# A change to a kernel

A Trainium2 kernel in raw Bass. Each change is traced through the code before it is run; then its result is given, and at the end why.

## The inputs

The reference program's inputs, by name, type and shape:

~~~text
L0_attn_a_x: float32 [8, 256, 128]
L0_attn_a_Wq: float32 [128, 128]
L0_attn_a_Wk: float32 [128, 128]
L0_attn_a_Wv: float32 [128, 128]
L0_attn_a_Wo: float32 [128, 128]
L0_attn_b_w_qkv: float32 [128, 3072]
L0_attn_b_w_out: float32 [1024, 128]
L0_ffn_gate_w: float32 [8, 128]
L0_ffn_gate_b: float32 [8]
L0_ffn_w1: float32 [8, 256, 128]
L0_ffn_b1: float32 [8, 256]
L0_ffn_w3: float32 [8, 256, 128]
L0_ffn_b3: float32 [8, 256]
L0_ffn_w2: float32 [8, 128, 128]
L0_ffn_b2: float32 [8, 128]
L0_ffn_sw1: float32 [256, 128]
L0_ffn_sb1: float32 [256]
L0_ffn_sw3: float32 [256, 128]
L0_ffn_sb3: float32 [256]
L0_ffn_sw2: float32 [128, 128]
L0_ffn_sb2: float32 [128]
L1_attn_a_W_Q: float32 [128, 128]
L1_attn_a_W_K: float32 [128, 128]
L1_attn_a_W_V: float32 [128, 128]
L1_attn_a_W_O: float32 [128, 128]
L1_attn_b_W_up: float32 [128, 256]
L1_attn_b_b_up: float32 [256]
L1_attn_b_conv_w: float32 [128, 3]
L1_attn_b_conv_b: float32 [128]
L1_attn_b_W_delta: float32 [128, 128]
L1_attn_b_b_delta: float32 [128]
L1_attn_b_W_B: float32 [128, 64]
L1_attn_b_b_B: float32 [64]
L1_attn_b_W_C: float32 [128, 64]
L1_attn_b_b_C: float32 [64]
L1_attn_b_A_log: float32 [128, 64]
L1_attn_b_D_skip: float32 [128]
L1_attn_b_W_down: float32 [128, 128]
L1_attn_b_b_down: float32 [128]
L1_ffn_gate_w: float32 [32, 128]
L1_ffn_w_gate_up: float32 [32, 128, 128]
L1_ffn_w_down: float32 [32, 64, 128]
L1_ffn_shared_w_gate_up: float32 [128, 128]
L1_ffn_shared_w_down: float32 [64, 128]
~~~

## The kernel

This version passes the check below. Parts that the changes do not touch are left out, as marked.

~~~python
from contextlib import ExitStack
import concourse.bass as bass
from concourse import mybir
LAYERS = 8
PASSES = 4
ALU = mybir.AluOpType
ACT = mybir.ActivationFunctionType
AX_X = mybir.AxisListType.X
F32 = mybir.dt.float32
BF16 = mybir.dt.bfloat16
F32R = mybir.dt.float32r
P = 128
T = 512
NT = T // P
L = 256
NB = T // L
H = 16
DA = 8
DB = 64
E0, K0 = 8, 2
E1, K1 = 32, 4
# ... lines 22 to 27 left out
    for name, width in parts:
# ... lines 29 to 53 left out
class Core:
    def __init__(self, nc, ctx, const_in, half_in, weights_in, up_in):
        self.nc, self.ctx = nc, ctx
        self.const_in, self.half_in, self.weights_in, self.up_in = const_in, half_in, weights_in, up_in
        self.const_at, self.half_at, self.group_at = tables()
        sb = self.sb
        self.const = sb("const", [P, self.const_at[1]])
        self.half = sb("half", [P, self.half_at[1]], BF16)
        self.weights = {g: sb(f"weights{g}", [P, self.group_at[g][1]]) for g in (3, 4, 5)}
        self.up_at = up_tables()
        self.up_high, self.up_low, self.up_whole = {}, {}, {}
# ... lines 65 to 69 left out
        self.base = sb("base", [P, 2, E1])
        self.banks = ctx.enter_context(nc.psum_tensor("banks", [P, 8, 512], F32))
        self.bank = [self.banks[:, i, :] for i in range(8)]
        self.tokens = [ctx.enter_context(nc.semaphore(f"tokens{p}")) for p in range(PASSES)]
        self.half_loaded = ctx.enter_context(nc.semaphore("half_loaded"))
        self.loaded_first = ctx.enter_context(nc.semaphore("loaded_first"))
        self.loaded = ctx.enter_context(nc.semaphore("loaded"))
        self.w_loaded = [ctx.enter_context(nc.semaphore(f"w_loaded{g}")) for g in range(6)]
        self.up_loaded = [ctx.enter_context(nc.semaphore(f"up_loaded{n}")) for n in range(2)]
# ... lines 79 to 82 left out
    def sb(self, name, shape, dt=F32):
        return self.ctx.enter_context(self.nc.sbuf_tensor(name, shape, dt, side="left"))
    def hold_weights(self, ctx, groups):
        for g in groups:
            self.weights[g] = ctx.enter_context(
                self.nc.sbuf_tensor(f"weights{g}", [P, self.group_at[g][1]], F32, side="left"))
    def hold_up(self, ctx, n):
# ... lines 90 to 95 stand in the diff
    def room(self, number):
        home, side = ExitStack(), ("right", "left")[number % 2]
        def sb(name, shape, dt=F32):
            return home.enter_context(self.nc.sbuf_tensor(f"{name}_{number}", shape, dt, side=side))
        return home, sb
    def table(self, act, name):
        if self.table_set != name:
            act.preload_act_table_set(name)
            self.table_set = name
    def load_tables(self, sp):
        rest = self.const_at[0]["cosq"][0]
        sp.dma_start(self.weights[0][:], self.weights_in[0]).then_inc(self.w_loaded[0], 16)
        sp.dma_start(self.const[:, rest:], self.const_in[:, rest:]).then_inc(self.loaded, 16)
        sp.dma_start(self.up_whole[0][:], self.up_in[0]).then_inc(self.up_loaded[0], 16)
        sp.dma_start(self.half[:], self.half_in).then_inc(self.half_loaded, 16)
        for g in range(1, 6):
            sp.dma_start(self.weights[g][:], self.weights_in[g]).then_inc(self.w_loaded[g], 16)
    def c(self, name):
        at, width = self.const_at[0][name]
        return self.const[:, at:at + width]
    def h(self, name):
        at, width = self.half_at[0][name]
        return self.half[:, at:at + width]
    def w(self, g, name):
        at, width = self.group_at[g][0][name]
        return self.weights[g][:, at:at + width]
    def up_parts(self, n, name):
        at, width = self.up_at[n][0][name]
        return self.up_high[n][:, at:at + width], self.up_low[n][:, at:at + width]
    def semaphores(self, layer, names):
        self.generations.pop(0).close()
        self.generations.append(self.ctx.enter_context(ExitStack()))
        self.opened += 1
        return {n: self.generations[-1].enter_context(self.nc.semaphore(f"{layer}{self.opened}_{n}")) for n in names}
# ... lines 130 to 146 left out
        def link(ins):
            self.count += 1
            ins.then_inc(self.sem, 1)
            engine.wait_ge(self.sem, self.count)
        return link
class Following:
    def __init__(self, piece, engine, nxt, host):
        self.piece, self.engine, self.done = piece, engine, 0
        self.count = nxt.pieces if nxt else 0
        self.upto = nxt.within[host] if nxt else []
    def slot(self, n):
        while self.done < self.count and self.done < self.upto[n]:
            self.piece(self.engine, 0, self.done)
            self.done += 1
    def rest(self):
# ... lines 162 to 171 left out
def keep_clock(k, pe, n, bank=5):
    for _ in range(n):
        pe.matmul(k.bank[bank][:], k.h("identb"), k.half[:, 0:512], start=True, stop=True)
def turn_in(k, x_in, nxt):
# ... lines 176 to 178 left out
    with ExitStack() as ctx:
        tok = ctx.enter_context(nc.sbuf_tensor("tok_in", [P, PASSES, NT, P], F32, side="left"))
        block = ctx.enter_context(nc.Block(no_gpsimd_drain=True))
# ... lines 182 to 226 left out
def turn_out(k, x_out):
    nc = k.nc
    s = k.semaphores("turn_out", ["turned", "copied", "stored"])
    with ExitStack() as ctx:
        tok = ctx.enter_context(nc.sbuf_tensor("tok_out", [P, PASSES, NT, P], F32, side="left"))
        block = ctx.enter_context(nc.Block(no_gpsimd_drain=True))
# ... lines 233 to 255 left out
PREP = ["n_cent", "n_sq", "n_copy", "n_var", "n_ln", "n_rstd", "n_out", "x_high", "x_low"]
# ... lines 257 to 263 left out
def prepare_scalar(k, act, s, p, n):
    if n == 0:
# ... lines 266 to 269 left out
        act.activation(k.xc[:], k.bank[7][:], ACT.Copy).then_inc(s["n_copy"], 1)
    if n == 1:
        act.wait_ge(s["n_var"], p + 1)
        k.table(act, "natural_log_exp_and_others")
        act.activation(k.sq[:], k.bank[7][:], ACT.Ln, bias=k.c("eps")).then_inc(s["n_ln"], 1)
        act.wait_ge(s["n_ln"], p + 1)
        act.activation(k.sq[:], k.sq[:], ACT.Exp, scale=-0.5).then_inc(s["n_rstd"], 1)
def prepare_gpsimd(k, pool, s, p):
    pool.wait_ge(s["n_rstd"], p + 1)
    pool.tensor_tensor(k.xn[:, p % 2, :], k.xc[:], k.sq[:], ALU.mult).then_inc(s["n_out"], 1)
def cut_scalar(k, act, s, p, x_high):
    act.wait_ge(s["n_out"], p + 1)
    act.activation(x_high[:, p % 2, :], k.xn[:, p % 2, :], ACT.Copy).then_inc(s["x_high"], 1)
# ... lines 283 to 286 left out
ROUTE = ["logits", "r_diff", "r_exp", "r_mask", "r_count", "r_split", "r_turned", "r_rows"]
# ... lines 288 to 302 left out
def route_turn(k, pe, s, p, split):
    pe.wait_ge(s["r_split"], p + 1)
    rows = split.shape[2]
# ... lines 306 to 312 left out
def route_vector(k, dve, s, link, buf, p, n, experts, choices, bias, seg, cap):
    E = experts
# ... lines 315 to 319 left out
    cw = buf["cw"][:, :, 0:E]
    W = buf["cw"].shape[2]
# ... lines 322 to 361 left out
        link(dve.tensor_copy(part(0), buf["cw"][:]))
        link(dve.tensor_tensor(buf["rest"][:], buf["cw"][:], part(0), ALU.subtract))
        link(dve.tensor_copy(part(1), buf["rest"][:]))
        link(dve.tensor_tensor(buf["rest"][:], buf["rest"][:], part(1), ALU.subtract))
        dve.tensor_copy(part(2), buf["rest"][:]).then_inc(s["r_split"], 1)
    if n == 5:
        dve.wait_ge(s["r_turned"], p + 1)
        rows = 3 * W
        dve.tensor_copy(buf["rows"][0:rows, p % 2, :], k.bank[7][:].bitcast(BF16)[0:rows, 0:T]) \
# ... lines 371 to 376 left out
    buf["cw"], buf["rest"] = sb("r_cw", [P, NT, width]), sb("r_rest", [P, NT, width])
    buf["split"] = sb("r_split", [P, NT, 3 * width], BF16)
    buf["rows"] = sb("r_rows", [P, 2, T], BF16)
# ... lines 380 to 382 left out
def linear_attention(k, number):
    nc = k.nc
    G, N = 0, DA
    ALL = PASSES * N
    width, step = k.up_at[0][1], 4 * P
    cuts = [slice(at, at + step) for at in range(0, width, step)]
# ... lines 389 to 391 left out
    links = Chain(s["links"])
    home, sb = k.room(number)
    q, qn, kk = sb("lin_q", [P, T]), sb("lin_qn", [P, 2, T]), sb("lin_k", [P, 2, T])
    q_low, k_low = sb("lin_q_low", [P, T]), sb("lin_k_low", [P, T])
    ksum, prod, inv = sb("lin_ksum", [P, T]), sb("lin_prod", [P, T]), sb("lin_inv", [P, T])
# ... lines 397 to 421 left out
        link = links.on(act)
# ... lines 423 to 437 left out
    def gpsimd(pool, p, n):
        if n == 1:
            prepare_gpsimd(k, pool, s, p)
        if n == 4:
            pool.wait_ge(s["ksum"], p + 1)
            pool.tensor_tensor(prod[:], ksum[:], q[:], ALU.mult).then_inc(s["prod"], 1)
        if n == 6:
            pool.wait_ge(s["inv"], p + 1)
            pool.tensor_tensor(qn[:, p % 2, :], q[:], inv[:], ALU.mult).then_inc(s["qn"], 1)
# ... lines 447 to 473 left out
    def programs(nxt, block, kv, state, weighted):
# ... lines 475 to 521 left out
        def _(pool):
            follow = Following(nxt.gpsimd, pool, nxt, "lin")
            for g in range(ALL):
# ... lines 525 to 536 left out
                if e in (2, 5, 7) and p < 3:
                    i = 3 * p + (2, 5, 7).index(e)
                    pool.wait_ge(s["up_high"], i + 1)
                    pool.tensor_tensor(k.up_low[0][:, cuts[i]], k.up_whole[0][:, cuts[i]],
                                       k.up_high[0][:, cuts[i]].bitcast(F32), ALU.subtract).then_inc(s["up_low"], 1)
            follow.rest()
        @block.vector
        def _(dve):
            follow = Following(nxt.vector, dve, nxt, "lin")
            def residual(p):
                dve.wait_ge(s["y"], N * (p + 1))
                dve.tensor_tensor(k.x[:, p, :], k.x[:, p, :], k.bank[6][:], ALU.add).then_inc(s["done"], 1)
            for g in range(ALL):
                p, e = g // N, g % N
                dve.wait_ge(s["v"], g + 1)
                dve.tensor_tensor(kv[:, g % 2, :], k.bank[g % 2][:], kk[:, p % 2, :], ALU.mult).then_inc(s["kv"], 1)
# ... lines 553 to 566 left out
def biased_ffn(k, number):
    nc = k.nc
    G, N, W = 1, E0 + 1, E0 + 1
    CW = (4, 6)
    ALL = PASSES * N
    s = k.semaphores("ffn0", ["dve", "h", "cw", "h1", "h3", "gate", "linear", "tanh", "act", "down",
                              "cw_turned", "cw_rows", "summed", "done"] + PREP + ROUTE)
    w = lambda name: k.w(G, name)
    links = Chain(s["dve"])
    home, sb = k.room(number)
# ... lines 577 to 579 left out
    def tensor(pe, p, n):
        if n == 0:
            if p == 0:
                pe.wait_ge(k.loaded, 16)
                pe.wait_ge(k.half_loaded, 16)
                pe.wait_ge(k.w_loaded[G], 16)
# ... lines 586 to 599 left out
    def scalar(act, p, n):
# ... lines 601 to 608 left out
        if n == 8:
            act.wait_ge(s["cw_turned"], p + 1)
            act.activation(cwr[0:W, p % 2, :], k.bank[7][0:W, :], ACT.Copy).then_inc(s["cw_rows"], 1)
    def gpsimd(pool, p, n):
        if n == 2:
            prepare_gpsimd(k, pool, s, p)
    def vector(dve, p, n):
        link = links.on(dve)
        if n == 0 and p == 0:
            dve.wait_ge(k.w_loaded[G], 16)
# ... lines 619 to 626 left out
    def run(nxt):
        s1 = [sb(f"ffn0_s1{c}", [P, 2, T]) for c in "gl"]
        hg, hl = sb("ffn0_hg", [P, 2, T]), sb("ffn0_hl", [P, 2, T])
        th = sb("ffn0_th", [P, 2, T])
        p1 = sb("ffn0_p1", [P, T])
# ... lines 632 to 634 left out
    def programs(nxt, block, s1, hg, hl, th, p1, a):
# ... lines 636 to 639 left out
        def _(pe):
# ... lines 641 to 657 left out
            def spread_weights(g):
# ... lines 659 to 663 left out
                pe.matmul(k.bank[CW[g % 2]][:], k.h("sel0")[0:3 * W, e * P:(e + 1) * P], buf["rows"][0:3 * W, p % 2, :],
                          start=True, stop=True).then_inc(s["cw"], 1)
            def down(g):
                p, e = g // N, g % N
                pe.wait_ge(s["act"], g + 1)
                if e == 0 and p >= 1:
                    pe.wait_ge(s["done"], p)
                pe.matmul(k.bank[5][:], w(f"w2{e}"), a[:, g % 2, :], start=(e == 0), stop=False) \
                    .then_inc(s["down"], 1)
                if e == N - 1:
                    pe.wait_ge(s["cw_rows"], p + 1)
                    pe.matmul(k.bank[5][:], w("b2")[0:W, :], cwr[0:W, p % 2, :], start=False, stop=True) \
                        .then_inc(s["summed"], 1)
# ... lines 677 to 690 left out
        def _(act):
            follow = Following(nxt.scalar, act, nxt, "ffn0")
            act.wait_ge(k.w_loaded[G], 16)
            k.table(act, "exp_and_others")
            def first(g, c):
# ... lines 696 to 699 left out
                act.activation(s1[c][:, g % 2, :], k.bank[2 * c][:], ACT.Identity,
                               bias=w("b1" + "gl"[c])[:, e:e + 1]).then_inc(s["h1"], 1)
            first(0, 0)
            first(0, 1)
            for g in range(ALL):
# ... lines 705 to 707 left out
                act.wait_ge(s["gate"], g + 1)
                if g >= 2:
                    act.wait_ge(s["act"], g - 1)
                act.activation(th[:, g % 2, :], hg[:, g % 2, :], ACT.Tanh, scale=ALPHA / 2).then_inc(s["tanh"], 1)
# ... lines 712 to 719 left out
        def _(pool):
            follow = Following(nxt.gpsimd, pool, nxt, "ffn0")
            for g in range(ALL):
                pool.wait_ge(s["h3"], 2 * g + 1)
                pool.tensor_scalar(hg[:, g % 2, :], hg[:, g % 2, :], LIMIT, -BIG, ALU.min, ALU.max) \
                    .then_inc(s["gate"], 1)
# ... lines 726 to 734 left out
        def _(dve):
            link = links.on(dve)
            follow = Following(nxt.vector, dve, nxt, "ffn0")
            def hidden(g):
                e = g % N
                for c, h in enumerate((hg, hl)):
                    dve.wait_ge(s["h1"], 2 * g + c + 1)
                    dve.wait_ge(s["h"], 4 * g + 2 * c + 2)
                    dve.scalar_tensor_tensor(h[:, g % 2, :], k.bank[2 * c + 1][:], w("b3" + "gl"[c])[:, e:e + 1],
                                             s1[c][:, g % 2, :], ALU.add, ALU.mult).then_inc(s["h3"], 1)
            def residual(p):
                dve.wait_ge(s["summed"], p + 1)
                dve.tensor_tensor(k.x[:, p, :], k.x[:, p, :], k.bank[5][:], ALU.add).then_inc(s["done"], 1)
            hidden(0)
            hidden(1)
            for g in range(ALL):
                dve.wait_ge(s["tanh"], g + 1)
                link(dve.scalar_tensor_tensor(p1[:], th[:, g % 2, :], 1.0, hg[:, g % 2, :], ALU.add, ALU.mult))
                dve.wait_ge(s["linear"], g + 1)
                link(dve.scalar_tensor_tensor(p1[:], hl[:, g % 2, :], 1.0, p1[:], ALU.add, ALU.mult))
                if g + 2 < ALL:
                    hidden(g + 2)
                dve.wait_ge(s["cw"], g + 1)
                if g >= 2:
                    dve.wait_ge(s["down"], g - 1)
                dve.tensor_tensor(a[:, g % 2, :], p1[:], k.bank[CW[g % 2]][:], ALU.mult).then_inc(s["act"], 1)
                dve.wait_ge(s["act"], g + 1)
                if g >= N and g % N == 0:
                    residual(g // N - 1)
                if g // N + 1 < PASSES:
                    vector(dve, g // N + 1, g % N)
                else:
                    follow.slot(g % N)
            residual(PASSES - 1)
            follow.rest()
    return Stage(s, home, N, {"lin": (1, 2, 3, 4, 5, 6, 7, 9), "wide": (0,) * 7 + (1, 3, 3, 3, 4, 4, 5, 7, 8)},
                 tensor, scalar, gpsimd, vector, run, prepared)
def rotary_attention(k, number):
    nc = k.nc
    G = 3
    NS = 4 * 2 * NB
    ALL = PASSES * NS
    RING, DEEP = 3, 3
# ... lines 778 to 784 stand in the diff
    table = lambda name: spread(k.c(name), [P, NB, L], 1)
    two = lambda ap: ap.rearrange("p (b t) -> p b t", b=NB)
    home, sb = k.room(number)
    vm = sb("rot_v_by_head", [P, 2, NT, H, 4 * DA])
    q, kk, km = sb("rot_q", [P, 2, T]), sb("rot_k", [P, T]), sb("rot_km", [P, 2, 4, T])
    t1, t2 = sb("rot_t1", [P, T]), sb("rot_t2", [P, T])
    def tensor(pe, p, n):
        if n == 6:
            if p == 0:
                pe.wait_ge(k.loaded, 16)
                pe.wait_ge(k.w_loaded[G], 16)
            if p >= 1:
                pe.wait_ge(s["vm"], p)
            if p >= 2:
                pe.wait_ge(s["done"], p - 1)
# ... lines 800 to 829 left out
    def gpsimd(pool, p, n):
        if n == 5 and p == 0:
            pool.memset(vm[:], 0.0).then_inc(s["cleared"], 1)
        if n == 8:
            prepare_gpsimd(k, pool, s, p)
        if n == 10:
            pool.wait_ge(s["roped"], 4 * p + 2)
            pool.tensor_tensor(q[:, p % 2, :], t1[:], t2[:], ALU.add).then_inc(s["q"], 1)
        if n == 12:
            pool.wait_ge(s["roped"], 4 * p + 4)
            pool.tensor_tensor(kk[:], t1[:], t2[:], ALU.add).then_inc(s["k"], 1)
            pool.wait_ge(s["k"], p + 1)
            for c in range(4):
                pool.tensor_scalar(km[:, p % 2, c, :], kk[:], k.c("rows")[:, c:c + 1], 1.0, ALU.mult, ALU.mult) \
                    .then_inc(s["km"], 1)
    def vector(dve, p, n):
        if 9 <= n < 13:
# ... lines 847 to 852 left out
            dve.tensor_tensor(two((t1, t2)[c % 2][:]), two(k.bank[7]), table(("cosq", "sinq", "cosk", "sink")[c]),
                              ALU.mult).then_inc(s["roped"], 1)
    def run(nxt):
        pin = sb("rot_pin", [P, RING, 2, 3 * P])
        pt = sb("rot_pt", [P, 2, 2, 3 * P])
        low = sb("rot_low", [P, RING, 2, 2])
        den, inv = sb("rot_den", [P, 2, NT, H]), sb("rot_inv", [P, NT, H])
        wide = sb("rot_wide", [P, NT, H, DA])
        shares, ot = sb("rot_shares", [P, T]), sb("rot_ot", [P, T])
# ... lines 862 to 864 left out
    def programs(nxt, block, pin, pt, low, den, inv, wide, shares, ot):
# ... lines 866 to 870 left out
        def _(pe):
            follow = Following(nxt.tensor, pe, nxt, "rot")
            def ahead(p, n):
# ... lines 874 to 876 left out
                if n == 6:
                    pe.wait_ge(s["vm"], PASSES)
                    pe.wait_ge(s["done"], PASSES - 1)
# ... lines 880 to 908 left out
            def weigh(i):
# ... lines 910 to 912 left out
                if i % NS == 0 and p >= 1:
                    pe.wait_ge(s["ot"], p)
# ... lines 915 to 922 left out
            def turn_shares(p):
                pe.wait_ge(s["wide"], p + 1)
# ... lines 925 to 931 left out
                ins.then_inc(s["wide_t"], 1)
            def output(p):
                pe.wait_ge(s["ot"], p + 1)
                pe.wait_ge(s["shares"], p + 1)
                pe.matmul(k.bank[7][:], w("wo"), ot[:], start=True, stop=True).then_inc(s["y"], 1)
            for i in range(ALL + DEEP):
                p, slot = i // NS, i % NS
# ... lines 939 to 944 left out
                if i < ALL:
                    ahead(p + 1, slot)
# ... lines 947 to 951 left out
            keep_clock(k, pe, WARM["residual"], bank=3)
        @block.scalar
        def _(act):
            follow = Following(nxt.scalar, act, nxt, "rot")
            def shared(p):
                act.wait_ge(s["wide_t"], p + 1)
                act.activation(shares[:], k.bank[7][:], ACT.Copy).then_inc(s["shares"], 1)
            for i in range(ALL):
                p, b, c, jj = stage(i)
                act.wait_ge(s["max"], i + 1)
                if i >= RING:
                    act.wait_ge(s["turned"], i - RING + 1)
                if i % NS == 0 and p >= 2:
                    act.wait_ge(s["inv"], p - 1)
                for m in range(2):
                    for t in range(2):
                        head = 4 * (2 * jj + m) + c
                        ins = act.activation(pin[:, i % RING, m, tiles[t]], k.bank[2 * (i % 2) + m][:, tiles[t]], ACT.Exp,
                                             bias=low[:, i % RING, t, m:m + 1],
# ... lines 971 to 974 left out
                if p + 1 < PASSES:
                    scalar(act, p + 1, i % NS)
                else:
                    follow.slot(i % NS)
            follow.rest()
            shared(PASSES - 1)
        @block.gpsimd
# ... lines 982 to 987 stand in the diff
            for p in range(PASSES):
                if p >= 1:
                    for n in range(NS):
                        gpsimd(pool, p, n)
                if p >= 1:
                    widen(p - 1)
                for i in (2 * p, 2 * p + 1):
                    cols = cuts[i]
                    pool.tensor_copy(k.up_high[1][:, cols], k.up_whole[1][:, cols]).then_inc(s["up_high"], 1)
# ... lines 997 to 1002 stand in the diff
        def _(dve):
            follow = Following(nxt.vector, dve, nxt, "rot")
            def ahead(p, n):
                if p < PASSES:
                    vector(dve, p, n)
                else:
                    follow.slot(n)
            def invert(p):
                dve.wait_ge(s["probs"], NS * (p + 1))
                if p >= 1:
                    dve.wait_ge(s["wide"], p)
                dve.reciprocal(inv[:], den[:, p % 2]).then_inc(s["inv"], 1)
            def normalise(p):
                dve.wait_ge(s["pv"], NS * (p + 1))
                dve.wait_ge(s["shares"], p + 1)
                if p >= 1:
                    dve.wait_ge(s["y"], p)
                dve.tensor_tensor(ot[:], k.bank[6][:], shares[:], ALU.mult).then_inc(s["ot"], 1)
            def residual(p):
                dve.wait_ge(s["y"], p + 1)
                dve.tensor_tensor(k.x[:, p, :], k.x[:, p, :], k.bank[7][:], ALU.add).then_inc(s["done"], 1)
            for i in range(ALL + DEEP):
                p, slot = i // NS, i % NS
                if p >= 1 and slot == DEEP and i < ALL:
                    normalise(p - 1)
                if p >= 1 and slot == 5:
                    residual(p - 1)
# ... lines 1030 to 1051 left out
def wide_attention(k, number):
    nc = k.nc
    G, HP = 2, H // 2
    NS = HP * NB
    ALL = PASSES * NS
    RING = 3
    s = k.semaphores("wide", ["proj", "moved", "v", "v_in", "scores", "max", "probs", "rden", "scaled", "turned",
                              "pt", "pv", "ot", "y", "done"] + PREP)
    at, _ = k.group_at[G][0]["wqkv"]
    wcol = lambda n: k.weights[G][:, at + n * P:at + (n + 1) * P]
    pair_of = lambda i: (i // NS, i % NS // NB, i % NB)
    home, sb = k.room(number)
# ... lines 1064 to 1094 left out
    def move(act, n):
# ... lines 1096 to 1099 left out
        act.activation(part[:, r, :], k.bank[7][:], ACT.Copy,
                       scale=float(DB) ** -0.5 if n % 2 == 0 else 1.0).then_inc(s["moved"], 1)
# ... lines 1102 to 1108 left out
    def tensor(pe, p, n):
        if n == 0:
            pe.wait_ge(k.w_loaded[G], 16)
# ... lines 1112 to 1123 left out
    def gpsimd(pool, p, n):
        if n == 2:
            prepare_gpsimd(k, pool, s, 0)
# ... lines 1127 to 1129 left out
    def run(nxt):
        pin = sb("wide_pin", [P, RING, 2, T])
        pt = sb("wide_pt", [P, 2, 2, T])
        low, den, rden = sb("wide_low", [P, RING, 4]), sb("wide_den", [P, RING, 4]), sb("wide_rden", [P, RING, 4])
        ot = sb("wide_ot", [P, HP, T])
        with nc.Block(no_gpsimd_drain=True) as block:
            programs(nxt, block, pin, pt, low, den, rden, ot)
    def programs(nxt, block, pin, pt, low, den, rden, ot):
# ... lines 1138 to 1141 left out
        def _(pe):
            follow = Following(nxt.tensor, pe, nxt, "wide")
# ... lines 1144 to 1148 left out
            def scores(i):
# ... lines 1150 to 1154 left out
                for t in range(2):
                    for m in range(2):
                        rows = slice(64 * m, 64 * m + 64)
# ... lines 1158 to 1171 left out
            def weigh(i):
# ... lines 1173 to 1175 left out
                if b == 0 and i >= 2:
                    pe.wait_ge(s["ot"], i // 2)
                if i % NS == 0 and p >= 1:
                    pe.wait_ge(s["done"], p)
# ... lines 1180 to 1184 left out
            def output(p):
                pe.wait_ge(s["ot"], HP * (p + 1))
# ... lines 1187 to 1224 left out
        def _(act):
            follow = Following(nxt.scalar, act, nxt, "wide")
            move(act, 2)
            for i in range(ALL + 2):
# ... lines 1229 to 1231 left out
                if i < ALL:
                    act.wait_ge(s["max"], i + 1)
                    if i >= RING:
                        act.wait_ge(s["turned"], i - RING + 1)
                    for m in range(2):
                        for t in range(2):
                            cols, n = slice(t * L, (t + 1) * L), 2 * m + t
                            ins = act.activation(pin[:, i % RING, m, cols], k.bank[2 * (i % 2) + m][:, cols], ACT.Exp,
                                                 bias=low[:, i % RING, n:n + 1],
# ... lines 1241 to 1248 left out
                if i >= 2 and i % 2 == 1:
# ... lines 1250 to 1253 left out
                    act.activation(ot[:, pair % HP, :], k.bank[6][:], ACT.Copy).then_inc(s["ot"], 1)
# ... lines 1255 to 1271 left out
        def _(dve):
            follow = Following(nxt.vector, dve, nxt, "wide")
            def residual(p):
                dve.wait_ge(s["y"], p + 1)
                dve.tensor_tensor(k.x[:, p, :], k.x[:, p, :], k.bank[6][:], ALU.add).then_inc(s["done"], 1)
            def invert(i):
                dve.wait_ge(s["probs"], i + 1)
                dve.reciprocal(rden[:, i % RING, :], den[:, i % RING, :]).then_inc(s["rden"], 1)
            for i in range(ALL + 2):
# ... lines 1281 to 1289 left out
                if i < ALL:
                    dve.wait_ge(s["scores"], i + 1)
                    dve.tensor_reduce(low[:, i % RING, :],
# ... lines 1293 to 1298 left out
                if p == PASSES - 1:
                    follow.slot(at_slot)
                if i >= NS + 2 and (i - 2) % NS == 0 and i < ALL + 2:
                    residual(p - 1)
            residual(PASSES - 1)
            follow.rest()
    return Stage(s, home, 9, {"ffn0": (1, 2, 3, 4, 5, 6, 7, 8, 9)}, tensor, scalar, gpsimd, vector, run)
def capped_ffn(k, number):
# ... lines 1307 to 1315 stand in the diff
    home, sb = k.room(number)
    buf = route_buffers(sb, E1, E1, k.base[:, number // 7, :])
    x_high, x_low = sb("ffn1_x_high", [P, 2, T], F32R), sb("ffn1_x_low", [P, 2, T], F32R)
    def tensor(pe, p, n):
        if n == 0:
            if p == 0:
                pe.wait_ge(k.w_loaded[G], 16)
# ... lines 1323 to 1327 left out
        if n == 5:
            route_logits(k, pe, s, p, G, E1)
        if n == 10:
            route_counts(k, pe, s, p, E1, buf["mask"])
# ... lines 1332 to 1342 left out
    def gpsimd(pool, p, n):
        if n == 3:
            prepare_gpsimd(k, pool, s, p)
    def vector(dve, p, n):
        link = links.on(dve)
        if n == 4:
            cut_vector(k, dve, s, p, x_high, x_low)
        if n in (5, 6, 7, 8, 11, 13):
# ... lines 1351 to 1361 stand in the diff
            if nxt and nxt.sync:
                nxt.sync(sp, 0)
        @block.tensor
        def _(pe):
            follow = Following(nxt and nxt.tensor, pe, nxt, "ffn1")
            def ahead(p, n):
                if p < PASSES:
# ... lines 1369 to 1372 left out
                follow.slot(n)
# ... lines 1374 to 1389 left out
            def spread_weights(g):
                p, n = g // N, g % N
                c = p * (N - 1) + n - 1
                if n == 1:
                    pe.wait_ge(s["r_rows"], p + 1)
                if c >= 2:
                    pe.wait_ge(s["act"], g - 1 if n >= 3 else g - 2)
                pe.matmul(k.bank[CW[c % 2]][:], k.h("sel1")[0:3 * E1, (n - 1) * P:n * P],
# ... lines 1398 to 1409 stand in the diff
            up(3)
            for g in range(ALL):
                if 1 <= g < ALL - 3:
                    up(g + 3)
# ... lines 1414 to 1446 stand in the diff
            follow = Following(nxt and nxt.vector, dve, nxt, "ffn1")
            def hidden(g):
                rows = slice(0, rows_of(g % N))
                i, o = g % 2, p1[:, g % RING, :]
                dve.wait_ge(s["tanh"], g + 1)
                dve.scalar_tensor_tensor(o[rows], th[rows, i, :], 1.0, k.bank[i][rows, :], ALU.add, ALU.mult) \
                    .then_inc(s["g_read"], 1)
                dve.wait_ge(s["g_read"], g + 1)
                dve.wait_ge(s["u"], g + 1)
                dve.tensor_tensor(o[rows], o[rows], k.bank[2 + i][rows, :], ALU.mult).then_inc(s["u_read"], 1)
            def weigh(g):
                p, n = g // N, g % N
# ... lines 1459 to 1465 stand in the diff
                else:
                    dve.wait_ge(s["cw"], c + 1)
                    dve.tensor_tensor(a[:, g % 2, :], o, k.bank[CW[c % 2]][:], ALU.mult).then_inc(s["act"], 1)
            def residual(p):
                dve.wait_ge(s["down"], (p + 1) * N)
                dve.tensor_tensor(k.x[:, p, :], k.x[:, p, :], k.bank[5][:], ALU.add).then_inc(s["done"], 1)
            hidden(0)
            hidden(1)
            weigh(0)
            hidden(2)
            hidden(3)
            for g in range(ALL):
                if 1 <= g < ALL - 3:
# ... lines 1479 to 1485 stand in the diff
                else:
                    follow.slot(g % N)
            residual(PASSES - 1)
            follow.rest()
    return Stage(s, home, N, {"rot": (0,) * 6 + (1, 3, 5, 7, 8, 10, 11, 12, 14, 17),
                              "ssm": (0,) * 8 + tuple(min(N, n // 3 + 1) for n in range(56))},
                 tensor, scalar, gpsimd, vector, run, prepared)
def state_space(k, number):
# ... lines 1494 to 1497 left out
    ALL = PASSES * NP
    s = k.semaphores("ssm", ["left", "left_in", "right", "right_in", "tanh_r", "conv", "tanh_c", "x", "delta", "z", "e", "u",
                             "ln", "b", "b_in", "c", "c_in", "gate", "ready", "rest", "split", "packed0", "packed1", "packed2", "packed3",
                             "bc", "a", "da", "dbx", "h", "hc", "red", "gated", "down", "dve", "acts", "resets", "done"] + PREP)
    w = lambda name: k.w(G, name)
    links, acts = Chain(s["dve"]), Chain(s["acts"])
# ... lines 1504 to 1513 stand in the diff
    def spot(i):
        return i % NP // 16, i % 16
    def sync(sp, p):
        sp.wait_ge(s["split"], 6 * (p + 1))
        if p >= 2:
            sp.wait_ge(s["bc"], 2 * NP * (p - 1))
# ... lines 1520 to 1523 left out
    def tensor(pe, p, n):
        if n == 7:
            if p == 0:
                pe.wait_ge(k.half_loaded, 16)
                pe.wait_ge(k.w_loaded[G], 16)
            if p >= 1:
                pe.wait_ge(s["c_in"], p)
            if p >= 2:
                pe.wait_ge(s["done"], p - 1)
# ... lines 1533 to 1535 left out
        if n == 15:
            pe.wait_ge(s["n_out"], p + 1)
            pe.matmul(k.bank[7][:], w("left"), k.xn[:, p % 2, :], start=True, stop=True).then_inc(s["left"], 1)
        if n == 17:
            pe.wait_ge(s["left_in"], p + 1)
            pe.matmul(k.bank[7][:], w("right"), k.xn[:, p % 2, :], start=True, stop=True).then_inc(s["right"], 1)
        if n == 27:
            pe.wait_ge(s["x"], p + 1)
            pe.wait_ge(s["right_in"], p + 1)
            pe.matmul(k.bank[7][:], w("delta"), xs[:, p % 2, :], start=True, stop=True).then_inc(s["delta"], 1)
        if n == 30:
            pe.wait_ge(s["z"], p + 1)
            pe.matmul(k.bank[7][:], w("wb"), xs[:, p % 2, :], start=True, stop=True).then_inc(s["b"], 1)
        if n == 33:
            pe.wait_ge(s["b_in"], p + 1)
            pe.matmul(k.bank[7][:], w("wc"), xs[:, p % 2, :], start=True, stop=True).then_inc(s["c"], 1)
    def scalar(act, p, n):
        link = acts.on(act)
        if n == 0 and p == 0:
            act.wait_ge(k.w_loaded[G], 16)
        if n == 7:
            prepare_scalar(k, act, s, p, 0)
        if n == 11:
            prepare_scalar(k, act, s, p, 1)
        if n == 16:
            act.wait_ge(s["left"], p + 1)
            act.activation(left[:, :, 2:L + 2], two(k.bank[7]), ACT.Identity, bias=w("b_left")) \
# ... lines 1563 to 1575 stand in the diff
            act.activation(z[:], k.bank[7][:], ACT.Identity, bias=w("b_delta")).then_inc(s["z"], 1)
        if n == 29:
            act.wait_ge(s["z"], p + 1)
            act.wait_ge(s["x"], p + 1)
            link(act.activation(e[:], z[:], ACT.Abs))
            act.activation(e[:], e[:], ACT.Exp, scale=-1.0).then_inc(s["e"], 1)
        if n == 31:
            act.wait_ge(s["b"], p + 1)
            act.activation(bm[:, p % 2, :], k.bank[7][:], ACT.Identity, bias=w("b_b")).then_inc(s["b_in"], 1)
        if n == 34:
            act.wait_ge(s["c"], p + 1)
            act.activation(cm[:, p % 2, :], k.bank[7][:], ACT.Identity, bias=w("b_c")).then_inc(s["c_in"], 1)
# ... lines 1588 to 1590 left out
        if n in (39, 40):
# ... lines 1592 to 1596 left out
            act.activation(parts[:, v, 0, :], (delta, dx)[v][:], ACT.Copy).then_inc(s["split"], 1)
        if n in (43, 44, 47, 48):
            part, v = (n - 39) // 4, (n - 39) % 4
            act.wait_ge(s["rest"], 4 * p + 2 * (part - 1) + v + 1)
            act.activation(parts[:, v, part, :], rest[:, v, :], ACT.Copy).then_inc(s["split"], 1)
    def gpsimd(pool, p, n):
        if n == 12:
            prepare_gpsimd(k, pool, s, p)
        if n in (41, 42, 45, 46):
            part, v = (n - 41) // 4, (n - 41) % 2
            whole = (delta, dx)[v][:] if part == 0 else rest[:, v, :]
            pool.wait_ge(s["split"], 6 * p + 2 * part + v + 1)
            pool.tensor_tensor(rest[:, v, :], whole, parts[:, v, part, :], ALU.subtract).then_inc(s["rest"], 1)
    taps = w("conv_w")
    def vector(dve, p, n):
        link = links.on(dve)
        if n == 0 and p == 0:
            dve.wait_ge(k.w_loaded[G], 16)
            link(dve.memset(left[:, :, 0:2], 0.0))
        if n == 17:
            dve.wait_ge(s["left_in"], p + 1)
            link(dve.tensor_scalar(two(conv[:]), left[:, :, 0:L], taps[:, 0:1], w("conv_b"), ALU.mult, ALU.add))
        if n == 18:
            link(dve.scalar_tensor_tensor(two(conv[:]), left[:, :, 1:L + 1], taps[:, 1:2], two(conv[:]),
                                          ALU.mult, ALU.add))
        if n == 19:
            dve.scalar_tensor_tensor(two(conv[:]), left[:, :, 2:L + 2], taps[:, 2:3], two(conv[:]),
# ... lines 1624 to 1635 stand in the diff
            dve.tensor_scalar(u[:], e[:], 1.0, None, ALU.add).then_inc(s["u"], 1)
        if n == 32:
            dve.wait_ge(s["u"], p + 1)
            link(dve.scalar_tensor_tensor(fix[:], u[:], 1.0, e[:], ALU.subtract, ALU.subtract))
        if n == 36:
            dve.wait_ge(s["ln"], p + 1)
            link(dve.tensor_tensor(fix[:], ln[:], fix[:], ALU.subtract))
        if n == 37:
            dve.scalar_tensor_tensor(delta[:], z[:], 0.0, fix[:], ALU.max, ALU.add).then_inc(s["ready"], 1)
        if n == 38:
            dve.wait_ge(s["ready"], 2 * p + 1)
            dve.tensor_tensor(dx[:], delta[:], xs[:, p % 2, :], ALU.mult).then_inc(s["ready"], 1)
    def run(nxt):
# ... lines 1649 to 1651 left out
        with nc.Block(no_gpsimd_drain=True) as block:
            programs(nxt, block, y, gated, dbx, h, hc)
    def programs(nxt, block, y, gated, dbx, h, hc):
# ... lines 1655 to 1660 left out
        def _(pe):
# ... lines 1662 to 1682 left out
            def project(p):
# ... lines 1684 to 1688 left out
                pe.matmul(k.bank[7][:], w("down"), gated[:], start=True, stop=True).then_inc(s["down"], 1)
            pe.wait_ge(s["resets"], 1)
            for i in range(ALL + HOLD):
# ... lines 1692 to 1699 left out
                elif i < ALL:
                    if i % NP == 8:
                        pe.wait_ge(s["done"], PASSES - 1)
# ... lines 1703 to 1707 left out
        def _(act):
# ... lines 1709 to 1711 left out
            for i in range(ALL):
                act.wait_ge(s["bc"], 2 * i + 1)
                spot_i = two(k.bank[DELTA[i % AHEAD]])[:, :, 1:]
                act.activation(spot_i, spot_i, ACT.Exp, scale=k.a_neg[:, i % NP:i % NP + 1]).then_inc(s["da"], 1)
# ... lines 1716 to 1737 left out
        def _(dve):
# ... lines 1739 to 1741 left out
            dve.tensor_scalar(k.a_neg[:], k.a_neg[:], -1.0, None, ALU.mult).then_inc(s["a"], 1)
# ... lines 1743 to 1751 left out
            def residual(p):
                dve.wait_ge(s["down"], p + 1)
                dve.scalar_tensor_tensor(k.x[:, p, :], k.bank[7][:], w("b_down"), k.x[:, p, :], ALU.add, ALU.add) \
                    .then_inc(s["done"], 1)
            for i in range(ALL + 1):
                if i < ALL:
# ... lines 1758 to 1762 left out
                    dve.tensor_tensor(dbx[:, i % AHEAD, :], k.bank[DELTA_X[i % AHEAD]][:], bm[:, i // NP % 2, :], ALU.mult) \
                        .then_inc(s["dbx"], 1)
                if i >= 1:
# ... lines 1766 to 1770 left out
                    dve.tensor_tensor_scan(h[:, n % HOLD, :], k.bank[DELTA[n % AHEAD]][:], dbx[:, n % AHEAD, :], 0.0,
                                           ALU.mult, ALU.add).then_inc(s["h"], 1)
                if i < ALL:
                    if i >= NP and i % NP == HOLD - 1:
                        finish(i // NP - 1)
                    if i >= NP and i % NP == HOLD + 2:
                        residual(i // NP - 1)
                    if i < ALL - NP:
                        vector(dve, i // NP + 1, i % NP)
                    else:
                        follow.slot(i % NP)
            follow.rest()
            finish(PASSES - 1)
            residual(PASSES - 1)
    return Stage(s, home, NP, {"ffn1": (8, 12, 13, 17, 19, 20, 23, 26, 29, 32, 36, 39, 41, 43, 45, 47, NP)},
                 tensor, scalar, gpsimd, vector, run, sync=sync)
def hybrid_kernel(nc, x_in, const_in, half_in, weights_in, up_in, x_out):
    with ExitStack() as ctx:
        k = Core(nc, ctx, const_in, half_in, weights_in, up_in)
        first, second = ExitStack(), ExitStack()
        k.hold_weights(first, (0, 1, 2))
        k.hold_up(first, 0)
        k.s_in = k.semaphores("turn_in", ["turned", "copied"])
        present = PLAN[0](k, 0)
        k.hold_whole(present.home, 0, "right")
        turn_in(k, x_in, present)
        for n in range(LAYERS):
# ... lines 1798 to 1803 stand in the diff
            present = following
        second.close()
        turn_out(k, x_out)
PLAN = [linear_attention, biased_ffn, wide_attention, biased_ffn,
        rotary_attention, capped_ffn, state_space, capped_ffn]
def kernel(**inputs):
    import numpy as np
    import concourse.bacc as bacc
    from concourse.bass_utils import run_bass_kernel_spmd
    const_at, half_at, group_at = tables()
# ... lines 1814 to 1817 left out
    def put(packed, where, name, a, rows=slice(0, P)):
        at, width = where[name]
        packed[rows, at:at + width] = a
# ... lines 1821 to 1830 left out
    scale = 1.0 / np.sqrt(np.float64(DA))
    cos, sin = np.cos(angle.astype(np.float64)), np.sin(angle.astype(np.float64)) * sign
    put(const, const_at[0], "cosq", cos * scale)
    put(const, const_at[0], "sinq", sin * scale)
# ... lines 1835 to 1872 left out
    def lay_up(n, name, a):
        at, width = up_tables()[n][0][name]
        ups[n][:, at:at + width] = a
    def lay(g, name, a):
        at, width = group_at[g][0][name]
# ... lines 1878 to 1945 left out
~~~

## The check

Each version is built for the chip and then run in the instruction-level simulator with its race detector on. The run must end, and the outputs must be finite and agree with the reference within bounds. A version can fail by a data race, a semaphore race, a deadlock, NaN or inf, wrong values, a read of memory that it has not written, or a refusal by the build. The simulator fills memory that was never written with NaN and refuses most reads of bytes that still belong to an earlier tile.

## Change 1, to the kernel above

~~~diff
--- before.py
+++ after.py
@@ -90,6 +90,10 @@
         width = self.up_at[n][1]
         self.up_high[n] = ctx.enter_context(self.nc.sbuf_tensor(f"up_high{n}", [P, width], F32R, side="left"))
         self.up_low[n] = ctx.enter_context(self.nc.sbuf_tensor(f"up_low{n}", [P, width], F32R, side="left"))
+    def hold_down(self, ctx):
+        width = E1 // 2 * P
+        self.down_high = ctx.enter_context(self.nc.sbuf_tensor("down_high", [P, width], F32R, side="left"))
+        self.down_low = ctx.enter_context(self.nc.sbuf_tensor("down_low", [P, width], F32R, side="left"))
     def hold_whole(self, ctx, n, side):
         self.up_whole[n] = ctx.enter_context(
             self.nc.sbuf_tensor(f"up_whole{n}", [P, self.up_at[n][1]], F32, side=side))
@@ -778,7 +782,8 @@
     width, step = k.up_at[1][1], 4 * P
     cuts = [slice(at, at + step) for at in range(0, width, step)]
     s = k.semaphores("rot", ["proj", "roped", "q", "k", "km", "vm", "cleared", "scores", "max", "probs", "turned", "pt", "pv",
-                             "links", "inv", "wide", "wide_t", "shares", "ot", "y", "done", "up_high", "up_low"] + PREP)
+                             "links", "inv", "wide", "wide_t", "shares", "ot", "y", "done", "up_high", "up_low", "down_high",
+                             "down_low"] + PREP)
     w = lambda name: k.w(G, name)
     stage = lambda i: (i // NS, i % NS // 8, i % 8 // 2, i % 2)
     tiles = (slice(0, P), slice(P, 3 * P))
@@ -982,6 +987,8 @@
         def _(pool):
             follow = Following(nxt.gpsimd, pool, nxt, "rot")
             pool.wait_ge(k.up_loaded[1], 16)
+            pool.wait_ge(k.w_loaded[4], 16)
+            down_at, _ = k.group_at[4][0]["d0"]
             def widen(p):
                 pool.wait_ge(s["inv"], p + 1)
                 pool.tensor_copy(wide[:], spread(inv[:], [P, NT, H, DA], 3)).then_inc(s["wide"], 1)
@@ -997,6 +1004,12 @@
                     pool.wait_ge(s["up_high"], i + 1)
                     pool.tensor_tensor(k.up_low[1][:, cols], k.up_whole[1][:, cols],
                                        k.up_high[1][:, cols].bitcast(F32), ALU.subtract).then_inc(s["up_low"], 1)
+                cols = cuts[p]
+                whole = k.weights[4][:, down_at + cols.start:down_at + cols.stop]
+                pool.tensor_copy(k.down_high[:, cols], whole).then_inc(s["down_high"], 1)
+                pool.wait_ge(s["down_high"], p + 1)
+                pool.tensor_tensor(k.down_low[:, cols], whole, k.down_high[:, cols].bitcast(F32), ALU.subtract) \
+                    .then_inc(s["down_low"], 1)
             follow.rest()
             widen(PASSES - 1)
         @block.vector
@@ -1307,9 +1320,10 @@
     nc = k.nc
     G, N = 4, E1 // 2 + 1
     CW = (4, 6)
-    RING = 5
+    RING, LAG = 5, 3
     ALL = PASSES * N
-    s = k.semaphores("ffn1", ["dve", "g", "u", "cw", "tanh", "g_read", "u_read", "act", "down", "done"] + PREP + ROUTE)
+    s = k.semaphores("ffn1", ["dve", "g", "u", "cw", "tanh", "g_read", "u_read", "act", "a_high", "a_low",
+                              "down", "done"] + PREP + ROUTE)
     w = lambda name: k.w(G, name)
     rows_of = lambda n: 64 if n == 0 else P
     links = Chain(s["dve"])
@@ -1351,11 +1365,13 @@
             route_vector(k, dve, s, link, buf, p, (5, 6, 7, 8, 11, 13).index(n), E1, K1, None, "seg1", True)
     def prepared(pe):
         pe.wait_ge(s["r_rows"], 1)
+    routed = lambda g: g // N * (N - 1) + max(0, g % N - 1)
     def run(nxt):
+        a_high, a_low = sb("ffn1_a_high", [P, LAG, T], F32R), sb("ffn1_a_low", [P, LAG, T], F32R)
         th, p1, a = sb("ffn1_th", [P, 2, T]), sb("ffn1_p1", [P, RING, T]), sb("ffn1_a", [P, 2, T])
         with nc.Block(no_gpsimd_drain=True) as block:
-            programs(nxt, block, th, p1, a)
-    def programs(nxt, block, th, p1, a):
+            programs(nxt, block, th, p1, a, a_high, a_low)
+    def programs(nxt, block, th, p1, a, a_high, a_low):
         @block.sync
         def _(sp):
             k.zero_stale(sp, s)
@@ -1398,12 +1414,21 @@
                           buf["rows"][0:3 * E1, p % 2, :], start=True, stop=True).then_inc(s["cw"], 1)
             def down(g):
                 p, n = g // N, g % N
-                pe.wait_ge(s["act"], g + 1)
                 if n == 0 and p >= 1:
                     pe.wait_ge(s["done"], p)
-                rows = rows_of(n)
-                pe.matmul(k.bank[5][:], w("sd" if n == 0 else f"d{n - 1}")[0:rows, :], a[0:rows, g % 2, :],
-                          start=(n == 0), stop=(n == N - 1)).then_inc(s["down"], 1)
+                if n == 0:
+                    pe.wait_ge(s["act"], g + 1)
+                    pe.matmul(k.bank[5][:], w("sd")[0:64, :], a[0:64, g % 2, :], start=True, stop=False) \
+                        .then_inc(s["down"], 1)
+                    return
+                c = routed(g)
+                high, low = k.down_high[:, (n - 1) * P:n * P], k.down_low[:, (n - 1) * P:n * P]
+                pe.wait_ge(s["a_high"], c + 1)
+                pe.matmul(k.bank[5][:], high, a_high[:, c % LAG, :], start=False, stop=False)
+                pe.matmul(k.bank[5][:], low, a_high[:, c % LAG, :], start=False, stop=False)
+                pe.wait_ge(s["a_low"], c + 1)
+                pe.matmul(k.bank[5][:], high, a_low[:, c % LAG, :], start=False, stop=(n == N - 1)) \
+                    .then_inc(s["down"], 1)
             up(0)
             up(1)
             up(2)
@@ -1414,33 +1439,56 @@
                 ahead(g // N + 1, g % N)
                 if g % N:
                     spread_weights(g)
-                if g >= 1:
-                    down(g - 1)
-            down(ALL - 1)
+                if g >= LAG:
+                    down(g - LAG)
+            for g in range(ALL - LAG, ALL):
+                down(g)
             follow.rest()
             keep_clock(k, pe, WARM["residual"], bank=3)
         @block.scalar
         def _(act):
             follow = Following(nxt and nxt.scalar, act, nxt, "ffn1")
             k.table(act, "exp_and_others")
+            def cut_a(g):
+                if g % N == 0:
+                    return
+                c = routed(g)
+                act.wait_ge(s["act"], g + 1)
+                if g > LAG:
+                    act.wait_ge(s["down"], g - LAG)
+                act.activation(a_high[:, c % LAG, :], a[:, g % 2, :], ACT.Copy).then_inc(s["a_high"], 1)
             for g in range(ALL):
                 rows, i = rows_of(g % N), g % 2
                 act.wait_ge(s["g"], g + 1)
                 if g >= 2:
                     act.wait_ge(s["g_read"], g - 1)
                 act.activation(th[0:rows, i, :], k.bank[i][0:rows, :], ACT.Tanh, scale=0.5).then_inc(s["tanh"], 1)
+                if g >= 5:
+                    cut_a(g - 5)
                 if g >= 3 and (g - 3) // N + 1 < PASSES:
                     scalar(act, (g - 3) // N + 1, (g - 3) % N)
                 elif g >= 3:
                     follow.slot((g - 3) % N)
                 k.table(act, "exp_and_others")
+            for g in range(ALL - 5, ALL):
+                cut_a(g)
             follow.rest()
             k.table(act, "natural_log_exp_and_others")
         @block.gpsimd
         def _(pool):
             follow = Following(nxt and nxt.gpsimd, pool, nxt, "ffn1")
-            for p in range(1, PASSES):
-                prepare_gpsimd(k, pool, s, p)
+            for g in range(ALL):
+                c = routed(g)
+                if g // N + 1 < PASSES:
+                    gpsimd(pool, g // N + 1, g % N + 2)
+                else:
+                    follow.slot(g % N)
+                if g % N:
+                    pool.wait_ge(s["a_high"], c + 1)
+                    if g > LAG:
+                        pool.wait_ge(s["down"], g - LAG)
+                    pool.tensor_tensor(a_low[:, c % LAG, :], a[:, g % 2, :], a_high[:, c % LAG, :].bitcast(F32),
+                                       ALU.subtract).then_inc(s["a_low"], 1)
             follow.rest()
         @block.vector
         def _(dve):
@@ -1459,7 +1507,9 @@
                 c = p * (N - 1) + n - 1
                 o = p1[:, g % RING, :]
                 dve.wait_ge(s["u_read"], g + 1)
-                if g >= 2:
+                if g >= 2 and (g - 2) % N:
+                    dve.wait_ge(s["a_low"], routed(g - 2) + 1)
+                elif g >= 2:
                     dve.wait_ge(s["down"], g - 1)
                 if n == 0:
                     dve.tensor_scalar(a[0:64, g % 2, :], o[0:64], 0.5, None, ALU.mult).then_inc(s["act"], 1)
@@ -1479,7 +1529,7 @@
                     hidden(g + 3)
                 if g:
                     weigh(g)
-                if g >= N and g % N == 0:
+                if g >= N and g % N == LAG - 1:
                     residual(g // N - 1)
                 if g // N + 1 < PASSES:
                     vector(dve, g // N + 1, g % N)
@@ -1504,10 +1554,12 @@
     home, sb = k.room(number)
     two = lambda ap: ap.rearrange("p (b t) -> p b t", b=NB)
     left = sb("ssm_left", [P, NB, L + 2])
-    right, gate = sb("ssm_right", [P, T]), sb("ssm_gate", [P, 2, T])
-    conv, tc, xs = sb("ssm_conv", [P, T]), sb("ssm_tc", [P, T]), sb("ssm_xs", [P, 2, T])
+    rest = sb("ssm_rest", [P, 2, T])
+    right, tc = rest[:, 0, :], rest[:, 1, :]
+    gate = sb("ssm_gate", [P, 2, T])
+    conv, xs = sb("ssm_conv", [P, T]), sb("ssm_xs", [P, 2, T])
     z, e, u, ln, fix = (sb(f"ssm_{name}", [P, T]) for name in ("z", "e", "u", "ln", "fix"))
-    delta, dx, rest = sb("ssm_delta", [P, T]), sb("ssm_dx", [P, T]), sb("ssm_rest", [P, 2, T])
+    delta, dx = sb("ssm_delta", [P, T]), sb("ssm_dx", [P, T])
     parts = sb("ssm_parts", [P, 2, 3, T], BF16)
     packed = sb("ssm_packed", [P, 2, 2, 4, T], BF16)
     bm, cm = sb("ssm_bm", [P, 2, T]), sb("ssm_cm", [P, 2, T])
@@ -1563,13 +1615,13 @@
                 .then_inc(s["left_in"], 1)
         if n == 18:
             act.wait_ge(s["right"], p + 1)
-            act.activation(right[:], k.bank[7][:], ACT.Identity, bias=w("b_right")).then_inc(s["right_in"], 1)
+            act.activation(right, k.bank[7][:], ACT.Identity, bias=w("b_right")).then_inc(s["right_in"], 1)
         if n == 21:
             k.table(act, "exp_and_others")
             act.wait_ge(s["right_in"], p + 1)
-            act.activation(gate[:, p % 2, :], right[:], ACT.Tanh, scale=0.5).then_inc(s["tanh_r"], 1)
+            act.activation(gate[:, p % 2, :], right, ACT.Tanh, scale=0.5).then_inc(s["tanh_r"], 1)
             act.wait_ge(s["conv"], p + 1)
-            act.activation(tc[:], conv[:], ACT.Tanh, scale=0.5).then_inc(s["tanh_c"], 1)
+            act.activation(tc, conv[:], ACT.Tanh, scale=0.5).then_inc(s["tanh_c"], 1)
             k.table(act, "natural_log_exp_and_others")
         if n == 28:
             act.wait_ge(s["delta"], p + 1)
@@ -1624,12 +1676,12 @@
                                      ALU.mult, ALU.add).then_inc(s["conv"], 1)
         if n == 23:
             dve.wait_ge(s["tanh_c"], p + 1)
-            link(dve.scalar_tensor_tensor(conv[:], tc[:], 1.0, conv[:], ALU.add, ALU.mult))
+            link(dve.scalar_tensor_tensor(conv[:], tc, 1.0, conv[:], ALU.add, ALU.mult))
         if n == 24:
             dve.tensor_scalar(xs[:, p % 2, :], conv[:], 0.5, None, ALU.mult).then_inc(s["x"], 1)
         if n == 25:
             dve.wait_ge(s["tanh_r"], p + 1)
-            dve.scalar_tensor_tensor(gate[:, p % 2, :], gate[:, p % 2, :], 1.0, right[:], ALU.add, ALU.mult) \
+            dve.scalar_tensor_tensor(gate[:, p % 2, :], gate[:, p % 2, :], 1.0, right, ALU.add, ALU.mult) \
                 .then_inc(s["gate"], 1)
         if n == 31:
             dve.wait_ge(s["e"], p + 1)
@@ -1798,6 +1850,7 @@
             if n == 4:
                 first.close()
                 k.hold_up(second, 1)
+                k.hold_down(second)
             following = PLAN[n + 1](k, n + 1) if n + 1 < LAYERS else None
             present.run(following)
             present.home.close()
~~~

### Trace

1. Hunks in the diff's order.
 - `hold_down`: `down_high` and `down_low`, F32R, [128, 2048], 8 KiB per partition each, left side.
 - `rot` semaphores gain `down_high` and `down_low`; the rot Pool block waits `w_loaded[4]` and cuts `cuts[p]` of the d weights each pass.
 - `ffn1`: `LAG = 3`, semaphores `a_high` and `a_low`, `routed`, three-slot buffers `a_high` and `a_low`.
 - PE `down(g)`: now three matmuls into bank 5 per pair of routed experts, issued three iterations late.
 - Activation: `cut_a(g - 5)` and a tail of five. Pool: a loop over g with pieces and `a_low`.
 - Vector: `weigh` waits on `a_low` or `down`; `residual` moves from `g % N == 0` to `g % N == LAG - 1`.
 - `ssm`: `right` and `tc` become halves of `rest`.
 - Layer 4: calls `k.hold_down(second)`.

2. Down weights. `width = E1 // 2 * P` = 2048, and `cuts[0..3]` have a step of 512, so four passes write columns 0 to 2047. Pool copies a slice, waits `down_high >= p + 1`, then subtracts. Source bytes are covered by `pool.wait_ge(k.w_loaded[4], 16)`. The wait on `down_high` also meets the rule that Pool to Pool through SBUF needs a semaphore. Both operands are in SBUF, so Pool may read them. Whether d0 to d15 lie side by side depends on left-out lines. The total of SBUF cannot be formed.

3. `ssm` overlay. `right` is last read by Vector at n = 25 and `tc` at n = 23. Pool writes `rest` at n = 41 and 42 after `split`, which follows `ready`, incremented by Vector at n = 37 and 38. In the next pass Activation writes `right` at n = 18, after its own reads of `rest` at n = 47 and 48, which `left_in` at n = 16, PE's wait on it and Activation's wait on the `right` semaphore cover. Pool's reads of `rest` at n = 45 and 46 precede the `rest` counts that those reads await. This closes.

4. Constants of `ffn1`: N = 32 // 2 + 1 = 17, ALL = 68. `down(g)` increments once for every g, so completion of `down(j)` makes the count j + 1. `routed(1) = 0`, `routed(16) = 15`, `routed(17) = 16`, `routed(18) = 16`, `routed(19) = 17`.

5. Slots of `a_high`. For n >= 4 the earlier user of slot `c % 3` is g - 3, whose completion is count g - 2. `cut_a` waits `act.wait_ge(s["down"], g - LAG)`, one less. Does something else order it? `cut_a(g)` runs in Activation iteration g + 5, after `act.wait_ge(s["g"], ...)` for g + 6. `up(g + 5)` is issued in PE iteration g + 2, after `down(g - 2)` of iteration g + 1. The Trainium skill's TensorE page says matmuls start and complete in program order, so the middle trips are ordered. In the tail the last `up(67)` is issued in PE iteration 64, after `down(60)`. `cut_a(64)` has c = 60, slot 0, last used by g = 61. `cw` for g = 64 is issued just before `down(61)`, and the wait asks only for 61. That overwrite is unordered on the printed lines. It is a possible race, late in the block.

6. First trips of Vector. `weigh(1)` has g < 2 and no slot wait. At g = 2, (g - 2) % N = 0, so the `elif` gives `dve.wait_ge(s["down"], 1)`, which is `down(0)`. PE issues `down(0)` in iteration 3, after `up(6)` and `spread_weights(3)`. The latter waits `act >= 2`, given by `weigh(0)` and `weigh(1)`. `down(0)` has p = 0, so no wait on `done`, and `act >= 1` is met. On the printed lines the first pass goes through. `weigh(3)` waits `a_low >= 1`, from Pool g = 1 after `cut_a(1)` in Activation iteration 6, where `g >= 7` comes from `up(6)`. That closes too.

7. Pass boundary on Vector. Before the change, `residual(0)` came at g = 17. Now the order is:
 - g = 17: `weigh(17)` waits for (15) % 17 != 0, so `a_low >= routed(15) + 1 = 15`; no residual.
 - g = 18: `weigh(18)` waits `a_low >= routed(16) + 1 = 16`; no residual.
 - g = 19: `weigh(19)` first, and only then `if g >= N and g % N == LAG - 1: residual(g // N - 1)`, that is 19 % 17 = 2, `residual(0)`.

8. What does `weigh(19)` wait for? (19 - 2) % 17 = 0, so the branch is `elif g >= 2: dve.wait_ge(s["down"], g - 1)`, a wait for 18. The count 18 is reached only when `down(17)` has completed.

9. What does `down(17)` wait for? p = 1 and n = 0, so `if n == 0 and p >= 1: pe.wait_ge(s["done"], p)`, a wait for `done >= 1`. The printed producer of the `done` count for pass 0 is `residual(0)`, whose add carries `.then_inc(s["done"], 1)`. It stands on the Vector queue behind the blocked `weigh(19)`.

10. Can another path supply the counts? The downs before it are g = 0 to 16, which give exactly 17. PE issues them through iteration 19 (`down(16)`), then in iteration 20 reaches `down(17)` and stops. The Vector queue is strict FIFO, so `residual(0)` cannot pass the wait. In the old code `residual(0)` at g = 17 preceded `weigh(19)`, so the same pair of waits was harmless. The cycle is `weigh(19)` -> `down(17)` -> `residual(0)` -> `weigh(19)`, independent of timing.

11. Remaining place: the Pool loop. At g = 18 it calls `gpsimd(pool, 2, 3)`, `prepare_gpsimd`, then cuts a. Its inputs come from slots that Activation can reach, and it does not break the cycle. The new bank 5 group starts at `sd` and ends with n = 16, high times `a_low`; start and stop flags are consistent.

12. Weighing. The unordered overwrite of step 5 lies at g = 64 of a block that cannot pass g = 19. The circular wait is met in layer 5, the first capped stage, on every schedule. The forecast is a deadlock at the first pass boundary of `ffn1`.

Verdict before the run: it deadlocks (chance of passing: 2 in 100).

### Result

The version deadlocked.

~~~text
DeadlockException: Deadlock detected!
simulate(): machine quiescent with 5 timeline(s) still parked — deadlock:
  Core 0: DVE waits for PE, PE waits for DVE.
  Core 0: DVE is stuck at I-13746 (EventSemaphore, just before kernel.py:1518): ffn17_down (Sem127) is 17 and must be >= 18. PE I-12040 (Matmult, kernel.py:1421) would add 1, but comes 1 instruction after I-12039, where PE is stuck; 50 more instructions would add to it.
  Core 0: PE is stuck at I-12039 (EventSemaphore, just before kernel.py:1421): ffn17_done (Sem126) is 0 and must be >= 1. DVE I-13749 (TensorTensor, kernel.py:1521) would add 1, but comes 2 instructions after I-13746, where DVE is stuck; 3 more instructions would add to it.
  Core 0: SP is stuck at I-11685 (DMACopy, kernel.py:1574): ssm8_split (Sem149) is 0 and must be >= 6. ACT I-13252 (Activation, kernel.py:1649) would add 1, but comes 200 instructions after I-12949, where ACT is stuck; 23 more instructions would add to it.
  Core 0: ACT is stuck at I-12949 (EventSemaphore, just before kernel.py:1465): ffn17_g (Sem136) is 24 and must be >= 25. PE I-12044 (Matmult, kernel.py:259) would add 1, but comes 4 instructions after I-12039, where PE is stuck; 43 more instructions would add to it.
  Core 0: PL is stuck at I-13340 (EventSemaphore, just before kernel.py:1490): ffn17_a_high (Sem129) is 17 and must be >= 18. ACT I-12953 (Activation, kernel.py:1459) would add 1, but comes 3 instructions after I-12949, where ACT is stuck; 46 more instructions would add to it.
~~~

## Trying a fix

Steps 7 to 10 hold: DVE needs `ffn17_down` 18 at `weigh(19)`, PE needs `ffn17_done` 1 before `down(17)`. `residual` must precede `weigh`. Step 5's short slot wait is mended too: `g - LAG + 1`, alike on Activation and Pool.

~~~diff
--- before.py
+++ after.py
@@ -1456,5 +1456,5 @@
                 act.wait_ge(s["act"], g + 1)
                 if g > LAG:
-                    act.wait_ge(s["down"], g - LAG)
+                    act.wait_ge(s["down"], g - LAG + 1)
                 act.activation(a_high[:, c % LAG, :], a[:, g % 2, :], ACT.Copy).then_inc(s["a_high"], 1)
             for g in range(ALL):
@@ -1487,5 +1487,5 @@
                     pool.wait_ge(s["a_high"], c + 1)
                     if g > LAG:
-                        pool.wait_ge(s["down"], g - LAG)
+                        pool.wait_ge(s["down"], g - LAG + 1)
                     pool.tensor_tensor(a_low[:, c % LAG, :], a[:, g % 2, :], a_high[:, c % LAG, :].bitcast(F32),
                                        ALU.subtract).then_inc(s["a_low"], 1)
@@ -1528,8 +1528,8 @@
                 if 1 <= g < ALL - 3:
                     hidden(g + 3)
+                if g >= N and g % N == LAG - 1:
+                    residual(g // N - 1)
                 if g:
                     weigh(g)
-                if g >= N and g % N == LAG - 1:
-                    residual(g // N - 1)
                 if g // N + 1 < PASSES:
                     vector(dve, g // N + 1, g % N)
~~~

The message shows `down` at 17 while `weigh(19)` is blocked, so `residual(0)` can run there; `done` then frees `down(17)`, whose count 18 frees `weigh(19)`. The longer slot waits ask for `down(g - 3)`, which needs no cut of g, so they close no new cycle. The risk is what the deadlock hid: the last pass, where pieces of `ssm` follow in left-out lines, the overlay on `rest`, and numerical bounds. Chance of passing: 76 in 100.

The patched version passed the check.

The run confirms that draining bank 5 before `weigh` lets every pass boundary through, and its unseen last pass too; no chip ran the patched version. The patch cures the deadlock and keeps the lag of three and the cut products. The two slot waits were not tested alone. For n = 1 to 3 the earlier user is g - 4, so `g - LAG + 1` asks one count more than those slots need.

## Why change 1 failed

The deciding rule comes from the code: a wait may not stand ahead, in its own queue, of the instruction that its producer needs. The PSUM page of the Trainium skill states that Vector's queue is strict FIFO, so a chip would hang too; no chip run shows it. In the passing kernel `residual(0)` stood at g = 17, two trips before `weigh(19)`, so the same kind of waits closed no cycle.

The trace in hindsight. The forecast was right, and steps 7 to 10 decided it. Step 3 rested partly on left-out lines: that `split` "follows `ready`" is not printed. Step 2 left the contiguity of d0 to d15 open. The passing run supports both in the simulator.

Step 5 named a second fault: `cut_a(64)` reuses the slot of c = 57, read by `down(61)`, yet waits only for `down >= 61` where 62 is needed. The deadlock stops before g = 64, so no run showed this race. The patched version asks for 62 there. Pool's wait gets the same form, though its wait on `a_high` already carries that order once Activation's wait is mended.

To carry over. When a change delays an accumulator's drain to a later trip, look at every wait that now stands ahead of it in its queue, in that trip and in the trips it was moved past, and check whether the awaited count needs a matmul that itself waits for the drain. When ring slots skip some steps, compute the reuse wait from the slot index.
